# A change to a kernel

A Trainium2 kernel in raw Bass. Each change is traced through the code before it is run; then its result is given, and at the end why.

## The inputs

From the reference program:

~~~python
kernel_name = 'mk_xattn_ffn_d2_seqx_r4_0936c1'
~~~

The reference program's inputs, by name, type and shape:

~~~text
x: float32 [4, 512, 512]
ctx_2048: float32 [4, 1601, 512]
mask_BxS2_ik0: int32 [4, 1601]
L0_xattn_wq: float32 [512, 512]
L0_xattn_bq: float32 [512]
L0_xattn_wkv: float32 [1024, 512]
L0_xattn_bkv: float32 [1024]
L0_xattn_wp: float32 [512, 512]
L0_xattn_bp: float32 [512]
L0_ffn_W1: float32 [2048, 512]
L0_ffn_W2: float32 [512, 2048]
L1_xattn_Wq: float32 [512, 512]
L1_xattn_bq: float32 [512]
L1_xattn_Wk: float32 [512, 512]
L1_xattn_bk: float32 [512]
L1_xattn_Wv: float32 [512, 512]
L1_xattn_bv: float32 [512]
L1_xattn_Wo: float32 [512, 512]
L1_xattn_bo: float32 [512]
L1_xattn_ln_gamma: float32 [512]
L1_xattn_ln_beta: float32 [512]
L1_xattn_residual_scale: float32 []
L1_ffn_W_up: float32 [512, 512]
L1_ffn_W_down: float32 [512, 512]
L1_ffn_W_gate: float32 [8, 512]
L1_ffn_W_expert: float32 [512, 512]
~~~

## The kernel

This version passes the check below. Parts that the changes do not touch are left out, as marked.

~~~python
from contextlib import ExitStack
import concourse.bass as bass
from concourse import mybir
F32 = mybir.dt.float32
F32R = mybir.dt.float32r
BF16 = mybir.dt.bfloat16
I32 = mybir.dt.int32
ALU = mybir.AluOpType
ACT = mybir.ActivationFunctionType
AX = mybir.AxisListType
P = 128
B, S, D, T, H, FF, NE = 4, 512, 512, 1601, 16, 2048, 8
DH = D // H
KT = D // P
RT = S // P
HPG = P // DH
NG = H // HPG
TT = -(-T // P)
TP = T + T % 2
TROWS = [min(P, T - P * i) for i in range(TT)]
KCH = [(0, 402), (402, 400), (802, 400), (1202, 400)]
MCH, MW, MV = [0, 400, 800, 1200], 402, 401
FT = FF // P
MAGIC = 12582912.0
ROOT = float(DH) ** 0.5
EPS = 1e-5
class Lane:
    def __init__(self, engine, sem):
        self.e, self.sem, self.n, self.seen = engine, sem, 0, {}
    def wait(self, *tokens):
        for t in tokens:
            if t is not None and self.seen.get(id(t[0]), 0) < t[1]:
                self.e.wait_ge(t[0], t[1])
                self.seen[id(t[0])] = t[1]
    def mark(self, instruction):
        instruction.then_inc(self.sem, 1)
        self.n += 1
        return self.sem, self.n
class Core:
    def __init__(self, nc, stack):
        self.nc = nc
        sem = lambda name: stack.enter_context(nc.semaphore(name))
        self.pe = Lane(nc.tensor, sem("pe_done"))
        self.act = Lane(nc.scalar, sem("act_done"))
        self.dve = Lane(nc.vector, sem("dve_done"))
        self.pool = Lane(nc.gpsimd, sem("pool_done"))
        self.sp = Lane(nc.sync, None)
        self.lanes = (self.pe, self.act, self.dve, self.pool, self.sp)
        self.dma_sems = [sem(f"dma_{i}") for i in range(24)]
        self.dma_count = {}
    def dma(self, k, dst, src, *tokens, lane=None):
        lane = lane or self.sp
        lane.wait(*tokens)
        dst, src = (x.bitcast(F32) if x.dtype == F32R else x for x in (dst, src))
        lane.e.dma_start(dst, src).then_inc(self.dma_sems[k], 16)
        self.dma_count[k] = self.dma_count.get(k, 0) + 16
        return self.dma_sems[k], self.dma_count[k]
    def fence(self):
        for k, n in self.dma_count.items():
            self.sp.wait((self.dma_sems[k], n))
        for lane in self.lanes[:4]:
            if lane.n:
                lane.wait((lane.sem, lane.n))
        self.nc.all_engine_barrier()
        for lane in self.lanes[:4]:
            if lane.n:
                lane.e.sem_clear(lane.sem)
        for k in self.dma_count:
            self.sp.e.sem_clear(self.dma_sems[k])
        self.nc.all_engine_barrier()
        for lane in self.lanes:
            lane.n, lane.seen = 0, {}
        self.dma_count = {}
class Ring:
    def __init__(self, buffers):
        self.buffers, self.free, self.at = buffers, [()] * len(buffers), -1
    def next(self):
        self.at = (self.at + 1) % len(self.buffers)
        return self.at, self.buffers[self.at]
    def reset(self):
        self.free, self.at = [()] * len(self.buffers), -1
def at(dram, i):
    if isinstance(i, int):
        return dram[i]
    names = "abcdef"[:len(dram.shape) - 1]
    return dram[bass.ds(i, 1)].rearrange(f"o {' '.join(names)} -> (o {names[0]}) {' '.join(names[1:])}")
def f32(ap):
    return ap.bitcast(F32)
def build(nc, a, out):
    stack = ExitStack()
    with stack:
        core = Core(nc, stack)
        pe, act, dve, pool, sp = core.lanes
        V, A, M, G = nc.vector, nc.scalar, nc.tensor, nc.gpsimd
        psum = stack.enter_context(nc.psum_tensor("psum", [P, 8, 512], F32))
        bank = lambda i: psum[:, i, :]
        banks = Ring([bank(i) for i in range(8)])
        def sbuf(scope, name, shape, dt=F32):
            return scope.enter_context(nc.sbuf_tensor(name, shape, dt))
        ident = sbuf(stack, "ident", [P, P])
        minus_half = sbuf(stack, "minus_half", [P, RT])
        def scratch(name, shape, dt=F32):
            return nc.dram_tensor(name, shape, dt).ap()
        k_hi = [scratch(f"k_hi{n}", (B * NG, P, TP)) for n in range(2)]
        k_lo = [scratch(f"k_lo{n}", (B * NG, P, TP)) for n in range(2)]
        v_rows = [scratch(f"v_rows{n}", (B, TT * P, D)) for n in range(2)]
        q_hi = [scratch(f"q_hi{n}", (B * NG, P, S)) for n in range(2)]
        q_lo = [scratch(f"q_lo{n}", (B * NG, P, S)) for n in range(2)]
        o_t = [scratch(f"o_t{n}", (B * NG, P, S)) for n in range(2)]
        x_mid = [scratch(f"x_mid{n}", (B, S, D)) for n in range(3)]
        x_in = a["x"]
        t0 = pool.mark(G.memset(ident[:], 0.0))
        pool.wait(t0)
        pool.mark(G.affine_select(out=ident[:], in_=ident[:], compare_op=ALU.not_equal, fill=1.0,
                                  base=0, pattern=[[-1, P]], channel_multiplier=1))
        dve.mark(V.memset(minus_half[:], -0.5))
        core.fence()
        def split(hi, lo, src, *tokens):
            act.wait(*tokens)
            h = act.mark(A.activation(hi, src, ACT.Copy))
            dve.wait(h, *tokens)
            return dve.mark(V.tensor_tensor(lo, src, f32(hi), ALU.subtract))
        def load_split_weight(scope, name, dram, stage, width):
            n = dram.shape[0] // P
# ... lines 125 to 134 left out
            return hi, lo, done
        def products(dst, terms, *tokens):
            pe.wait(*tokens)
            for n, (lhs, rhs) in enumerate(terms):
                m = M.matmul(dst, lhs, rhs, start=(n == 0), stop=(n == len(terms) - 1))
            return pe.mark(m)
        def three(l_hi, l_lo, r_hi, r_lo):
            return [(l_hi, r_hi), (l_hi, r_lo), (l_lo, r_hi)]
        def layer_norm(rows, normed, small, *tokens):
# ... lines 144 to 151 left out
            s = dve.mark(V.tensor_scalar(ve[:], mv[:, :, 1], EPS, None, ALU.add))
            pool.wait(s)
            s = pool.mark(G.tensor_tensor(r[:], ve[:], minus_half[:], ALU.pow))
            dve.wait(s)
# ... lines 156 to 167 left out
        def norm_small(scope, tag):
            return (sbuf(scope, f"stats_{tag}", [P, RT, 6]), sbuf(scope, f"mv_{tag}", [P, RT, 2]),
                    sbuf(scope, f"ve_{tag}", [P, RT]), sbuf(scope, f"r_{tag}", [P, RT]),
                    sbuf(scope, f"t_{tag}", [P, RT]))
        def quantise(rows, scale, recip, *tokens):
            dve.wait(*tokens)
            s = dve.mark(V.tensor_reduce(scale[:], rows[:], AX.X, ALU.max, apply_absolute_value=True))
# ... lines 175 to 186 left out
        def transposed(rows, use, *tokens):
            for k in range(KT):
                i, dst = banks.next()
                pe.wait(*banks.free[i], *tokens)
                for r in range(RT):
                    m = M.transpose(dst[:, r * P:(r + 1) * P], rows[:, r, k * P:(k + 1) * P], ident[:])
                banks.free[i] = (use(k, dst, pe.mark(m)),)
            return banks.free[i][0]
        def load_rows(k, dst, dram, i, *tokens):
            return core.dma(k, dst[:], at(dram, i).rearrange("(r p) d -> p r d", p=P), *tokens)
        def store_rows(k, dram, i, src, *tokens):
            return core.dma(k, at(dram, i).rearrange("(r p) d -> p r d", p=P), src[:], *tokens)
        def quantised_weight(scope, name, dram, stage_rows):
            wt = sbuf(scope, f"{name}_t", [P, KT, D], BF16)
            scale = sbuf(scope, f"{name}_scale", [P, KT])
            recip = sbuf(scope, f"{name}_recip", [P, KT])
            got = core.dma(0, stage_rows[:], dram.rearrange("(r p) d -> p r d", p=P))
            q = quantise(stage_rows, scale, recip, got)
            def keep(k, src, token):
                act.wait(token)
                return act.mark(A.activation(wt[:, k, :], src, ACT.Copy))
            return wt, scale, transposed(stage_rows, keep, q)
        def row_of(dst, columns, *tokens):
            i, ps = banks.next()
            pe.wait(*banks.free[i], *tokens)
            for r in range(RT):
                m = M.matmul(ps[:, r * P:(r + 1) * P], columns[:, r:r + 1].to_broadcast([P, P]), ident[:],
                             start=True, stop=True)
            token = pe.mark(m)
            act.wait(token)
            banks.free[i] = (act.mark(A.activation(dst, ps, ACT.Copy)),)
            return banks.free[i][0]
        def start_loop():
            core.fence()
            banks.reset()
        def end_loop():
            core.fence()
            banks.reset()
        def kv_projection():
            with ExitStack() as scope:
# ... lines 227 to 245 left out
                with nc.Fori(0, B) as b:
# ... lines 247 to 256 left out
                    for n in range(2):
# ... lines 258 to 279 left out
                        for t, rows in enumerate(TROWS):
# ... lines 281 to 289 left out
                            banks.free[i] = (dve.mark(V.tensor_tensor(v_out[s][0:rows, :], ps[0:rows, :],
                                                                      bv[n][0:rows, :], ALU.add)),)
                            v_free[s] = (core.dma(6 + s, at(v_rows[n], b)[t * P:t * P + rows, :],
                                                  v_out[s][0:rows, :], *banks.free[i]),)
                    end_loop()
        def store_q(n, b, g, parts, token, s):
            core.dma(8 + s, at(q_hi[n], b * NG + g), parts[0][:], token)
            return core.dma(8 + s, at(q_lo[n], b * NG + g), parts[1][:], token)
        def q_projection_0():
            with ExitStack() as scope:
# ... lines 300 to 309 left out
                wt, w_step, _ = quantised_weight(scope, "wq0", a["wq0"], rows)
                core.dma(1, bq[:], a["bq0"])
                start_loop()
                with nc.Fori(0, B) as b:
# ... lines 314 to 317 left out
                    def keep(k, src, token):
                        act.wait(token)
                        return act.mark(A.activation(xq_t[:, k, :], src, ACT.Copy))
                    ready = transposed(normed, keep, s)
                    free = [(), ()]
                    for g in range(NG):
                        i, ps = banks.next()
                        done = products(ps, [(wt[:, k, g * P:(g + 1) * P], xq_t[:, k, :]) for k in range(KT)],
                                        ready, *banks.free[i])
# ... lines 327 to 331 left out
                        dve.wait(t)
                        h = dve.mark(V.tensor_scalar(hi[:], f[:], bq[:, g:g + 1], None, ALU.add))
                        dve.wait(h)
                        l = dve.mark(V.scalar_tensor_tensor(out=lo[:], in0=f[:], scalar=bq[:, g:g + 1],
                                                            in1=f32(hi[:]), op0=ALU.add, op1=ALU.subtract))
                        free[g % 2] = (store_q(0, b, g, (hi, lo), l, g % 2),)
                    end_loop()
        def q_projection_1():
            with ExitStack() as scope:
# ... lines 341 to 346 left out
                parts = [[sbuf(scope, f"q1_part{i}{j}", [P, S], F32R) for j in range(2)] for i in range(2)]
                stage = Ring([sbuf(scope, f"q1_stage{i}", [P, 512]) for i in range(4)])
                w_hi, w_lo, _ = load_split_weight(scope, "wq1", a["wq1_t"], stage, D)
                core.dma(5, bq[:], a["bq1"])
                start_loop()
                with nc.Fori(0, B) as b:
                    got = load_rows(0, rows, x_mid[1], b)
                    s = layer_norm(rows, normed, small, got)
                    ready = transposed(normed, lambda k, src, t: split(x_hi[:, k, :], x_lo[:, k, :], src, t), s)
                    free = [(), ()]
                    for g in range(NG):
                        i, ps = banks.next()
                        terms = []
                        for k in range(KT):
                            terms += three(w_hi[:, k, g * P:(g + 1) * P], w_lo[:, k, g * P:(g + 1) * P],
                                           x_hi[:, k, :], x_lo[:, k, :])
                        done = products(ps, terms, ready, *banks.free[i])
                        hi, lo = parts[g % 2]
                        act.wait(done, *free[g % 2])
                        h = act.mark(A.activation(hi[:], ps, ACT.Identity, bias=bq[:, g:g + 1]))
                        dve.wait(h, *free[g % 2])
                        l = dve.mark(V.scalar_tensor_tensor(out=lo[:], in0=ps, scalar=bq[:, g:g + 1],
                                                            in1=f32(hi[:]), op0=ALU.add, op1=ALU.subtract))
                        banks.free[i] = (l,)
                        free[g % 2] = (store_q(1, b, g, (hi, lo), l, g % 2),)
                    end_loop()
        def attention(n):
            first = n == 0
            NQ = 3 if first else 4
            with ExitStack() as scope:
                k_st = [sbuf(scope, f"k_st{n}{s}", [P, HPG, TP], F32R) for s in range(NG)]
                q_st = [sbuf(scope, f"q_st{n}{s}", [P, HPG, S], F32R) for s in range(NG)]
                v_st = [sbuf(scope, f"v_st{n}{s}", [P, TT, P]) for s in range(NG)]
                probs = Ring([sbuf(scope, f"probs{n}{i}", [P, HPG, S]) for i in range(2)])
                ones = sbuf(scope, f"ones{n}", [P, DH])
                acc_sb = sbuf(scope, f"acc_sb{n}", [P, S])
                den_sb = sbuf(scope, f"den_sb{n}", [P, S])
                rec = sbuf(scope, f"rec{n}", [P, S])
                o_sb = sbuf(scope, f"o_sb{n}", [P, S])
                scores = Ring([psum[:, 0:2, :], psum[:, 2:4, :]])
                small_banks = Ring([bank(4), bank(5)])
                acc, den = bank(6), bank(7)
                dve.mark(V.memset(ones[:], 1.0))
                if first:
                    neg_max = sbuf(scope, "neg_max", [P, HPG, RT, DH])
                    win_max = sbuf(scope, "win_max", [P, HPG, RT, 4])
                    max_hi = sbuf(scope, "max_hi", [P, HPG, RT], F32R)
                    dve.mark(V.memset(neg_max[:], 0.0))
                    for s in range(NG):
                        dve.mark(V.memset(f32(k_st[s][96:128, :, :]), 1.0))
                else:
                    mask_i = sbuf(scope, "mask_i", [P, B, TT], I32)
                    bound = sbuf(scope, "bound", [P, B, TT])
                    top = sbuf(scope, "top", [P, TT])
                    got = core.dma(9, mask_i[:], a["mask_t"])
                    dve.wait(got)
                    s_ = dve.mark(V.tensor_scalar(bound[:], mask_i[:], 0.5, 100.0 * ROOT, ALU.is_gt, ALU.mult))
                    dve.wait(s_)
                    dve.mark(V.tensor_scalar(bound[:], bound[:], 50.0 * ROOT, None, ALU.subtract))
                loaded = {}
                def load(s, unit, b, g, *tokens):
                    for quarter in range(NQ):
                        rows = slice(quarter * DH, (quarter + 1) * DH)
                        k_src = (k_hi, k_lo, k_hi, k_lo)[quarter][n]
                        q_src = (q_hi, q_hi, q_lo, q_lo)[quarter][n]
                        core.dma(s, k_st[s][rows, :, :], at(k_src, unit).rearrange("(j d) t -> d j t", d=DH),
                                 *tokens)
                        core.dma(s, q_st[s][rows, :, :], at(q_src, unit).rearrange("(j d) t -> d j t", d=DH))
                    v_src = at(v_rows[n], b)[:, g * P:(g + 1) * P]
                    core.dma(s, v_st[s][:, 0:TT - 1, :],
                             v_src[0:(TT - 1) * P, :].rearrange("(t p) c -> p t c", p=P))
                    loaded[s] = core.dma(s, v_st[s][0:TROWS[-1], TT - 1, :], v_src[(TT - 1) * P:T, :])
                def max_pass(s):
                    pieces, done = [], {}
                    def window(j, r, c):
                        i, ps = small_banks.next()
                        pe.wait(loaded.get(s), *small_banks.free[i])
                        m = pe.mark(M.matmul(ps[:, 0:MW], q_st[s][0:96, j, r * P:(r + 1) * P],
                                             k_st[s][0:96, j, MCH[c]:MCH[c] + MW], start=True, stop=True))
                        dve.wait(m)
                        done[j] = dve.mark(V.tensor_reduce(win_max[:, j, r, c:c + 1], ps[:, 0:MV], AX.X, ALU.max))
                        small_banks.free[i] = (done[j],)
                    def columns(j):
                        dve.wait(done[j])
                        t = dve.mark(V.tensor_reduce(neg_max[:, j, :, 0], win_max[:, j, :, :], AX.X, ALU.max,
                                                     negate=True))
                        dve.wait(t)
                        t = dve.mark(V.tensor_copy(max_hi[:, j, :], neg_max[:, j, :, 0]))
                        dve.wait(t)
                        done[j] = dve.mark(V.tensor_tensor(neg_max[:, j, :, 1], neg_max[:, j, :, 0],
                                                           f32(max_hi[:, j, :]), ALU.subtract))
                    def turn(j):
                        i, ps = small_banks.next()
                        pe.wait(done[j], *small_banks.free[i])
                        for r in range(RT):
                            m = M.matmul(ps[96:128, r * P:(r + 1) * P], neg_max[:, j, r, :], ident[:],
                                         start=True, stop=True)
                        t = pe.mark(m)
                        dve.wait(t)
                        max_ready[s] = dve.mark(V.tensor_copy(q_st[s][96:128, j, :], ps[96:128, :]))
                        small_banks.free[i] = (max_ready[s],)
                    for j in range(HPG):
                        for r in range(RT):
                            for c in range(4):
                                pieces.append(lambda j=j, r=r, c=c: window(j, r, c))
                                if j and r == 0 and c == 2:
                                    pieces.append(lambda j=j: turn(j - 1))
                        pieces.append(lambda j=j: columns(j))
                    pieces.append(lambda: None)
                    pieces.append(lambda: turn(HPG - 1))
                    return pieces
                max_ready = {}
                state = {}
                def attend(s, unit, b, pieces, spread):
                    todo = list(pieces)
                    tiles = {}
                    def score_tile(t):
                        rows = TROWS[t]
                        pi, pr = probs.next()
                        done = []
                        for pair in range(2):
                            i, ps = scores.next()
                            pe.wait(loaded.get(s), max_ready.get(s), *scores.free[i])
                            for jj in range(2):
                                j = 2 * pair + jj
                                m = M.matmul(ps[0:rows, jj, :], k_st[s][:, j, t * P:t * P + rows],
                                             q_st[s][:, j, :], start=True, stop=True)
                            m = pe.mark(m)
                            dst = pr[0:rows, 2 * pair:2 * pair + 2, :]
                            if first:
                                act.wait(m, *probs.free[pi])
                                e = act.mark(A.activation(dst, ps[0:rows], ACT.Exp, scale=1.0 / ROOT))
                                scores.free[i] = (e,)
                            else:
                                dve.wait(m, *probs.free[pi])
                                c = dve.mark(V.tensor_scalar(dst, ps[0:rows], top[0:rows, t:t + 1], -50.0 * ROOT,
                                                             ALU.min, ALU.max))
                                scores.free[i] = (c,)
                                act.wait(c)
                                e = act.mark(A.activation(dst, dst, ACT.Exp, scale=1.0 / ROOT))
                            done.append(e)
                        tiles[t] = (pi, pr, done)
                    def value_tile(t):
                        rows = TROWS[t]
                        pi, pr, done = tiles.pop(t)
                        pe.wait(*done)
                        if t == 0:
                            pe.wait(*state.get("acc_free", ()))
                        for dst, weights in ((acc, None), (den, ones)):
                            for j in range(HPG):
                                w = v_st[s][0:rows, t, j * DH:(j + 1) * DH] if weights is None else ones[0:rows, :]
                                m = M.matmul(dst[j * DH:(j + 1) * DH, :], w, pr[0:rows, j, :],
                                             start=(t == 0), stop=(t == TT - 1))
                        probs.free[pi] = (pe.mark(m),)
                        return probs.free[pi][0]
                    for t in range(TT + 1):
                        if t < TT:
                            score_tile(t)
                        quota = -(-len(todo) // max(1, TT - t)) if t >= spread else 0
                        half = quota // 2
                        for _ in range(min(half, len(todo))):
                            todo.pop(0)()
                        if t:
                            last = value_tile(t - 1)
                        for _ in range(min(quota - half, len(todo))):
                            todo.pop(0)()
                    act.wait(last, *state.get("sb_free", ()))
                    d = act.mark(A.activation(den_sb[:], den, ACT.Copy))
                    c = act.mark(A.activation(acc_sb[:], acc, ACT.Copy))
                    state["acc_free"] = (c,)
                    dve.wait(d, *state.get("sb_free", ()))
                    r = dve.mark(V.reciprocal(rec[:], den_sb[:]))
                    if not first:
                        dve.wait(r)
                        u = dve.mark(V.scalar_tensor_tensor(out=den_sb[:], in0=den_sb[:], scalar=-1.0, in1=rec[:],
                                                            op0=ALU.mult, op1=ALU.mult))
                        dve.wait(u)
                        r = dve.mark(V.scalar_tensor_tensor(out=rec[:], in0=den_sb[:], scalar=2.0 - 1e-8,
                                                            in1=rec[:], op0=ALU.add, op1=ALU.mult))
                    dve.wait(r, c, *state.get("o_free", ()))
                    o = dve.mark(V.tensor_tensor(o_sb[:], acc_sb[:], rec[:], ALU.mult))
                    state["sb_free"] = (o,)
                    state["o_free"] = (core.dma(8, at(o_t[n], unit), o_sb[:], o, lane=act if False else None),)
                    return last
                def run_all(pieces):
                    for p in pieces:
                        p()
                def batch(b, more):
                    if not first:
                        top_ready = dve.mark(V.tensor_copy(top[:], bound[:, b, :] if isinstance(b, int) else
                                                           bound[:, bass.ds(b, 1), :].rearrange("p o t -> p (o t)")))
                        dve.wait(top_ready)
                    done = {}
                    for g in range(NG):
                        ahead = g + 2
                        if ahead < NG or more:
                            nb = b if ahead < NG else b + 1
                            load(ahead % NG, nb * NG + ahead % NG, nb, ahead % NG,
                                 *((done[ahead - NG],) if ahead >= NG else ()))
                        nxt = (g + 1) % NG
                        pieces = max_pass(nxt) if first and (g + 1 < NG or more) else []
                        done[g] = attend(g, b * NG + g, b, pieces, 0)
                def reset():
                    core.fence()
                    for ring in (probs, scores, small_banks):
                        ring.reset()
                    loaded.clear()
                    max_ready.clear()
                    state.clear()
                load(0, 0, 0, 0)
                load(1, 1, 0, 1)
                if first:
                    pe.wait((dve.sem, dve.n))
                    run_all(max_pass(0))
                reset()
                with nc.Fori(0, B - 1) as b:
                    batch(b, True)
                    reset()
                batch(B - 1, False)
                reset()
                banks.reset()
        def out_projection_0():
            with ExitStack() as scope:
                o_cols = sbuf(scope, "o0_cols", [P, KT, S])
                o_rows = sbuf(scope, "o0_rows", [P, RT, D])
                rows = sbuf(scope, "o0_x", [P, RT, D])
# ... lines 573 to 579 left out
                row_of(w_row[:], w_step, (dve.sem, dve.n))
                core.dma(1, bp[:], a["bp0"].partition_broadcast(P))
                start_loop()
                with nc.Fori(0, B) as b:
                    for g in range(NG):
                        got = core.dma(0, o_cols[:, g, :], at(o_t[0], b * NG + g))
                    got_x = load_rows(1, rows, x_in, b)
                    def keep_rows(k, src, token):
                        act.wait(token)
                        return act.mark(A.activation(o_rows[:, k, :], src, ACT.Copy))
                    s = transposed(o_cols, keep_rows, got)
                    s = quantise(o_rows, step, recip, s)
                    def keep(k, src, token):
                        act.wait(token)
                        return act.mark(A.activation(oq_t[:, k, :], src, ACT.Copy))
                    ready = transposed(o_rows, keep, s)
                    for r in range(RT):
                        i, ps = banks.next()
                        done = products(ps, [(oq_t[:, k, r * P:(r + 1) * P], wt[:, k, :]) for k in range(KT)],
                                        ready, *banks.free[i])
# ... lines 600 to 603 left out
                        dve.wait(t, got_x)
                        t = dve.mark(V.tensor_tensor(y[:, r, :], y[:, r, :], bp[:], ALU.add))
                        dve.wait(t)
                        t = dve.mark(V.tensor_tensor(rows[:, r, :], rows[:, r, :], y[:, r, :], ALU.add))
                    store_rows(2, x_mid[0], b, rows, t)
                    end_loop()
        def ffn_0():
            with ExitStack() as scope:
                stage = Ring([sbuf(scope, f"f0_stage{i}", [P, 512]) for i in range(2)])
                w1_hi, w1_lo, _ = load_split_weight(scope, "w1", a["w1_t"], stage, FF)
                w2_hi, w2_lo, _ = load_split_weight(scope, "w2", a["w2_t"], stage, D)
# ... lines 615 to 622 left out
                g_lo = [sbuf(scope, f"f0_g_lo{i}", [P, S], F32R) for i in range(2)]
                hidden = Ring([bank(i) for i in range(4)])
                start_loop()
                with nc.Fori(0, B) as b:
                    got = load_rows(0, rows, x_mid[0], b)
                    s = layer_norm(rows, normed, small, got)
                    ready = transposed(normed, lambda k, src, t: split(x_hi[:, k, :], x_lo[:, k, :], src, t), s)
                    hidden.reset()
                    freed = {}
                    made = {}
                    def first_half(f):
                        i, ps = hidden.next()
                        terms = []
                        for k in range(KT):
# ... lines 637 to 639 left out
                        q, ge = code[f % 2], gelu[f % 2]
                        dve.wait(done, *freed.get(f - 2, ()))
                        t = dve.mark(V.tensor_scalar(q, ps, 10.0, -32768.0, ALU.mult, ALU.max))
                        hidden.free[i] = (t,)
                        dve.wait(t)
                        t = dve.mark(V.tensor_scalar(q, q, 32767.0, MAGIC, ALU.min, ALU.add))
                        dve.wait(t)
                        t = dve.mark(V.tensor_scalar(q, q, MAGIC, 0.1, ALU.subtract, ALU.mult))
                        act.wait(t, *freed.get(f - 2, ()))
                        t = act.mark(A.activation(ge, q, ACT.Gelu_apprx_tanh))
                        made[f] = split(g_hi[f % 2][:], g_lo[f % 2][:], ge, t, *freed.get(f - 2, ()))
                    def second_half(f):
                        pe.wait(made[f])
                        if f == 0:
                            pe.wait(ready)
                        for r in range(RT):
                            terms = three(g_hi[f % 2][:, r * P:(r + 1) * P], g_lo[f % 2][:, r * P:(r + 1) * P],
                                          w2_hi[:, f, :], w2_lo[:, f, :])
                            for m_, (lhs, rhs) in enumerate(terms):
                                m = M.matmul(bank(4 + r), lhs, rhs, start=(f == 0 and m_ == 0),
                                             stop=(f == FT - 1 and m_ == 2))
                        freed[f] = (pe.mark(m),)
                    dve.wait(ready)
                    act.wait(ready)
                    pe.wait(ready)
                    first_half(0)
                    for f in range(FT):
# ... lines 667 to 822 left out
    columns = lambda v: c(v.reshape(KT, P).T)
# ... lines 824 to 842 left out
def kernel(**inputs):
    import concourse.bacc as bacc
    from concourse.bass_utils import run_bass_kernel_spmd
    nc = bacc.Bacc("TRN2", target_bir_lowering=False, num_devices=1)
    arrays = {f"in_{k}": v for k, v in laid_out(inputs).items()}
    args = {k[3:]: nc.dram_tensor(k, v.shape, mybir.dt.from_np(v.dtype), kind="ExternalInput").ap()
            for k, v in arrays.items()}
    result = nc.dram_tensor("result", (B, S, D), F32, kind="ExternalOutput").ap()
    build(nc, args, result)
    return run_bass_kernel_spmd(nc, [arrays], core_ids=[0]).results[0]["result"]
~~~

## The check

Each version is built for the chip and then run in the instruction-level simulator with its race detector on. The run must end, and the outputs must be finite and agree with the reference within bounds. A version can fail by a data race, a semaphore race, a deadlock, NaN or inf, wrong values, a read of memory that it has not written, or a refusal by the build. The simulator fills memory that was never written with NaN and refuses most reads of bytes that still belong to an earlier tile.

## Change 1, to the kernel above

~~~diff
--- before.py
+++ after.py
@@ -23,6 +23,9 @@
 FT = FF // P
 MAGIC = 12582912.0
 ROOT = float(DH) ** 0.5
+POOLED = [0, 1, 3, 5, 7, 9, 11]
+FIRST_SUM = 2
+LAG = 2
 EPS = 1e-5
 class Lane:
     def __init__(self, engine, sem):
@@ -377,19 +380,25 @@
                 k_st = [sbuf(scope, f"k_st{n}{s}", [P, HPG, TP], F32R) for s in range(NG)]
                 q_st = [sbuf(scope, f"q_st{n}{s}", [P, HPG, S], F32R) for s in range(NG)]
                 v_st = [sbuf(scope, f"v_st{n}{s}", [P, TT, P]) for s in range(NG)]
-                probs = Ring([sbuf(scope, f"probs{n}{i}", [P, HPG, S]) for i in range(2)])
+                probs = Ring([sbuf(scope, f"probs{n}{i}", [P, HPG, S]) for i in range(3)])
+                pooled = sbuf(scope, f"pooled{n}", [P, HPG, S])
                 ones = sbuf(scope, f"ones{n}", [P, DH])
                 acc_sb = sbuf(scope, f"acc_sb{n}", [P, S])
                 den_sb = sbuf(scope, f"den_sb{n}", [P, S])
                 rec = sbuf(scope, f"rec{n}", [P, S])
                 o_sb = sbuf(scope, f"o_sb{n}", [P, S])
-                scores = Ring([psum[:, 0:2, :], psum[:, 2:4, :]])
-                small_banks = Ring([bank(4), bank(5)])
+                W = 1 if first else 2
+                if first:
+                    scores = Ring([psum[:, i:i + 1, :] for i in range(2)])
+                    windows = Ring([psum[:, 2:4, :], psum[:, 4:6, :]])
+                else:
+                    scores = Ring([psum[:, 2 * i:2 * i + 2, :] for i in range(3)])
+                    windows = Ring([])
                 acc, den = bank(6), bank(7)
                 dve.mark(V.memset(ones[:], 1.0))
                 if first:
                     neg_max = sbuf(scope, "neg_max", [P, HPG, RT, DH])
-                    win_max = sbuf(scope, "win_max", [P, HPG, RT, 4])
+                    win_max = sbuf(scope, "win_max", [P, HPG, RT, 2])
                     max_hi = sbuf(scope, "max_hi", [P, HPG, RT], F32R)
                     dve.mark(V.memset(neg_max[:], 0.0))
                     for s in range(NG):
@@ -419,97 +428,139 @@
                 def max_pass(s):
                     pieces, done = [], {}
                     def window(j, r, c):
-                        i, ps = small_banks.next()
-                        pe.wait(loaded.get(s), *small_banks.free[i])
-                        m = pe.mark(M.matmul(ps[:, 0:MW], q_st[s][0:96, j, r * P:(r + 1) * P],
-                                             k_st[s][0:96, j, MCH[c]:MCH[c] + MW], start=True, stop=True))
+                        i, ps = windows.next()
+                        pe.wait(loaded.get(s), *windows.free[i])
+                        for w in range(2):
+                            start = MCH[2 * c + w]
+                            m = M.matmul(ps[:, w, 0:MW], q_st[s][0:96, j, r * P:(r + 1) * P],
+                                         k_st[s][0:96, j, start:start + MW], start=True, stop=True)
+                        m = pe.mark(m)
                         dve.wait(m)
-                        done[j] = dve.mark(V.tensor_reduce(win_max[:, j, r, c:c + 1], ps[:, 0:MV], AX.X, ALU.max))
-                        small_banks.free[i] = (done[j],)
+                        done[j] = dve.mark(V.tensor_reduce(win_max[:, j, r, c:c + 1], ps[:, :, 0:MV], AX.XY, ALU.max))
+                        windows.free[i] = (done[j],)
                     def columns(j):
-                        dve.wait(done[j])
-                        t = dve.mark(V.tensor_reduce(neg_max[:, j, :, 0], win_max[:, j, :, :], AX.X, ALU.max,
+                        two = slice(j, j + 2)
+                        dve.wait(done[j + 1])
+                        t = dve.mark(V.tensor_reduce(neg_max[:, two, :, 0], win_max[:, two, :, :], AX.X, ALU.max,
                                                      negate=True))
                         dve.wait(t)
-                        t = dve.mark(V.tensor_copy(max_hi[:, j, :], neg_max[:, j, :, 0]))
+                        t = dve.mark(V.tensor_copy(max_hi[:, two, :], neg_max[:, two, :, 0]))
                         dve.wait(t)
-                        done[j] = dve.mark(V.tensor_tensor(neg_max[:, j, :, 1], neg_max[:, j, :, 0],
-                                                           f32(max_hi[:, j, :]), ALU.subtract))
+                        done[j] = dve.mark(V.tensor_tensor(neg_max[:, two, :, 1], neg_max[:, two, :, 0],
+                                                           f32(max_hi[:, two, :]), ALU.subtract))
                     def turn(j):
-                        i, ps = small_banks.next()
-                        pe.wait(done[j], *small_banks.free[i])
-                        for r in range(RT):
-                            m = M.matmul(ps[96:128, r * P:(r + 1) * P], neg_max[:, j, r, :], ident[:],
-                                         start=True, stop=True)
+                        i, ps = windows.next()
+                        pe.wait(done[j], *windows.free[i])
+                        for jj in range(2):
+                            for r in range(RT):
+                                m = M.matmul(ps[96:128, jj, r * P:(r + 1) * P], neg_max[:, j + jj, r, :], ident[:],
+                                             start=True, stop=True)
                         t = pe.mark(m)
                         dve.wait(t)
-                        max_ready[s] = dve.mark(V.tensor_copy(q_st[s][96:128, j, :], ps[96:128, :]))
-                        small_banks.free[i] = (max_ready[s],)
+                        max_ready[s] = dve.mark(V.tensor_copy(q_st[s][96:128, j:j + 2, :], ps[96:128, :, :]))
+                        windows.free[i] = (max_ready[s],)
                     for j in range(HPG):
                         for r in range(RT):
-                            for c in range(4):
+                            for c in range(2):
                                 pieces.append(lambda j=j, r=r, c=c: window(j, r, c))
-                                if j and r == 0 and c == 2:
-                                    pieces.append(lambda j=j: turn(j - 1))
-                        pieces.append(lambda j=j: columns(j))
+                                if j == 2 and r == 1 and c == 0:
+                                    pieces.append(lambda: turn(0))
+                        if j % 2:
+                            pieces.append(lambda j=j: columns(j - 1))
                     pieces.append(lambda: None)
-                    pieces.append(lambda: turn(HPG - 1))
+                    pieces.append(lambda: turn(2))
                     return pieces
                 max_ready = {}
                 state = {}
-                def attend(s, unit, b, pieces, spread):
+                def attend(s, unit, b, pieces):
                     todo = list(pieces)
+                    total, ticks = len(todo), 4 * TT - 4
+                    ran = [0]
                     tiles = {}
-                    def score_tile(t):
+                    def tick():
+                        ran[0] += 1
+                        while todo and (total - len(todo)) * ticks < total * ran[0]:
+                            todo.pop(0)()
+                    def begin(t):
+                        pi, pr = probs.next()
+                        tiles[t] = (pi, pr, [], probs.free[pi])
+                        probs.free[pi] = ()
+                    def score(t, j):
                         rows = TROWS[t]
-                        pi, pr = probs.next()
-                        done = []
-                        for pair in range(2):
-                            i, ps = scores.next()
-                            pe.wait(loaded.get(s), max_ready.get(s), *scores.free[i])
-                            for jj in range(2):
-                                j = 2 * pair + jj
-                                m = M.matmul(ps[0:rows, jj, :], k_st[s][:, j, t * P:t * P + rows],
-                                             q_st[s][:, j, :], start=True, stop=True)
-                            m = pe.mark(m)
-                            dst = pr[0:rows, 2 * pair:2 * pair + 2, :]
-                            if first:
-                                act.wait(m, *probs.free[pi])
-                                e = act.mark(A.activation(dst, ps[0:rows], ACT.Exp, scale=1.0 / ROOT))
-                                scores.free[i] = (e,)
-                            else:
-                                dve.wait(m, *probs.free[pi])
-                                c = dve.mark(V.tensor_scalar(dst, ps[0:rows], top[0:rows, t:t + 1], -50.0 * ROOT,
-                                                             ALU.min, ALU.max))
-                                scores.free[i] = (c,)
-                                act.wait(c)
-                                e = act.mark(A.activation(dst, dst, ACT.Exp, scale=1.0 / ROOT))
-                            done.append(e)
-                        tiles[t] = (pi, pr, done)
-                    def value_tile(t):
+                        pi, pr, done, buffer_free = tiles[t]
+                        i, ps = scores.next()
+                        pe.wait(loaded.get(s), max_ready.get(s), *scores.free[i])
+                        for w in range(W):
+                            m = M.matmul(ps[0:rows, w, :], k_st[s][:, j + w, t * P:t * P + rows],
+                                         q_st[s][:, j + w, :], start=True, stop=True)
+                        m = pe.mark(m)
+                        dst = pr[0:rows, j:j + W, :]
+                        if first:
+                            act.wait(m, *buffer_free)
+                            e = act.mark(A.activation(dst, ps[0:rows], ACT.Exp, scale=1.0 / ROOT))
+                            scores.free[i] = (e,)
+                        else:
+                            dve.wait(m, *buffer_free)
+                            c = dve.mark(V.tensor_scalar(dst, ps[0:rows], top[0:rows, t:t + 1], -50.0 * ROOT,
+                                                         ALU.min, ALU.max))
+                            scores.free[i] = (c,)
+                            act.wait(c)
+                            e = act.mark(A.activation(dst, dst, ACT.Exp, scale=1.0 / ROOT))
+                        done.append(e)
+                    def pool_sum(t):
+                        k = POOLED.index(t) if t in POOLED else 0
+                        if not k:
+                            return
+                        before = tiles[POOLED[0]] if k == 1 else None
+                        pool.wait(*tiles[t][2], state.get("pool"), *(state.get("pooled_free", ()) if k == 1 else ()))
+                        state["pool"] = pool.mark(G.tensor_tensor(pooled[:], before[1][:] if before else pooled[:],
+                                                                  tiles[t][1][:], ALU.add))
+                        probs.free[tiles[t][0]] += (state["pool"],)
+                        if before:
+                            probs.free[before[0]] += (state["pool"],)
+                    def values(t):
                         rows = TROWS[t]
-                        pi, pr, done = tiles.pop(t)
+                        pi, pr, done, _ = tiles[t]
                         pe.wait(*done)
                         if t == 0:
                             pe.wait(*state.get("acc_free", ()))
-                        for dst, weights in ((acc, None), (den, ones)):
-                            for j in range(HPG):
-                                w = v_st[s][0:rows, t, j * DH:(j + 1) * DH] if weights is None else ones[0:rows, :]
-                                m = M.matmul(dst[j * DH:(j + 1) * DH, :], w, pr[0:rows, j, :],
-                                             start=(t == 0), stop=(t == TT - 1))
-                        probs.free[pi] = (pe.mark(m),)
-                        return probs.free[pi][0]
-                    for t in range(TT + 1):
+                        for j in range(HPG):
+                            m = M.matmul(acc[j * DH:(j + 1) * DH, :], v_st[s][0:rows, t, j * DH:(j + 1) * DH],
+                                         pr[0:rows, j, :], start=(t == 0), stop=(t == TT - 1))
+                        probs.free[pi] += (pe.mark(m),)
+                    def sums(t):
+                        if t in POOLED:
+                            return None
+                        rows = TROWS[t]
+                        pi, pr, done, _ = tiles[t]
+                        for j in range(HPG):
+                            m = M.matmul(den[j * DH:(j + 1) * DH, :], ones[0:rows, :], pr[0:rows, j, :],
+                                         start=(t == FIRST_SUM), stop=False)
+                        probs.free[pi] += (pe.mark(m),)
+                    for t in range(TT + LAG):
                         if t < TT:
-                            score_tile(t)
-                        quota = -(-len(todo) // max(1, TT - t)) if t >= spread else 0
-                        half = quota // 2
-                        for _ in range(min(half, len(todo))):
-                            todo.pop(0)()
-                        if t:
-                            last = value_tile(t - 1)
-                        for _ in range(min(quota - half, len(todo))):
-                            todo.pop(0)()
+                            begin(t)
+                            for j in range(0, HPG // 2, W):
+                                score(t, j)
+                            tick()
+                        if t >= LAG:
+                            values(t - LAG)
+                            tick()
+                        if t < TT:
+                            for j in range(HPG // 2, HPG, W):
+                                score(t, j)
+                            pool_sum(t)
+                            tick()
+                        if t >= LAG:
+                            sums(t - LAG)
+                            tick()
+                    while todo:
+                        todo.pop(0)()
+                    pe.wait(state["pool"])
+                    for j in range(HPG):
+                        m = M.matmul(den[j * DH:(j + 1) * DH, :], ones[:], pooled[:, j, :], start=False, stop=True)
+                    last = pe.mark(m)
+                    state["pooled_free"] = (last,)
                     act.wait(last, *state.get("sb_free", ()))
                     d = act.mark(A.activation(den_sb[:], den, ACT.Copy))
                     c = act.mark(A.activation(acc_sb[:], acc, ACT.Copy))
@@ -526,7 +577,7 @@
                     dve.wait(r, c, *state.get("o_free", ()))
                     o = dve.mark(V.tensor_tensor(o_sb[:], acc_sb[:], rec[:], ALU.mult))
                     state["sb_free"] = (o,)
-                    state["o_free"] = (core.dma(8, at(o_t[n], unit), o_sb[:], o, lane=act if False else None),)
+                    state["o_free"] = (core.dma(8, at(o_t[n], unit), o_sb[:], o),)
                     return last
                 def run_all(pieces):
                     for p in pieces:
@@ -545,10 +596,10 @@
                                  *((done[ahead - NG],) if ahead >= NG else ()))
                         nxt = (g + 1) % NG
                         pieces = max_pass(nxt) if first and (g + 1 < NG or more) else []
-                        done[g] = attend(g, b * NG + g, b, pieces, 0)
+                        done[g] = attend(g, b * NG + g, b, pieces)
                 def reset():
                     core.fence()
-                    for ring in (probs, scores, small_banks):
+                    for ring in (probs, scores, windows):
                         ring.reset()
                     loaded.clear()
                     max_ready.clear()
~~~

### Trace

1. Hunks in order.
 - Constants `POOLED = [0, 1, 3, 5, 7, 9, 11]`, `FIRST_SUM = 2`, `LAG = 2`.
 - `probs` grows from 2 to 3 slots, and a new SBUF buffer `pooled` appears. In the first attention `scores` becomes banks 0 and 1 singly and `windows` becomes pairs 2-3 and 4-5. In the second, `scores` is pairs 0-1, 2-3, 4-5 and `windows` is empty. `win_max` shrinks to 2 columns.
 - `max_pass`: two windows per reduction with `AX.XY`; `columns` and `turn` take two heads at a time.
 - `attend`: split into `begin`, `score`, `pool_sum`, `values`, `sums`, `tick`; GpSimd adds seven tiles into `pooled`; `den` gets six tile sums plus one sum of `pooled`.
 - The o_t store loses a `lane` argument that was always None; the `attend` call and `reset` follow the new names.

2. Space. DH=32, HPG=4, NG=4, TT=13, TP=1602. Bytes per partition: k_st 4×25632=102528; q_st 4×8192=32768; v_st 4×6656=26624; probs 3×8192=24576; pooled 8192; ones 128; four 2048 buffers 8192; neg_max 2048, win_max 128, max_hi 64; ident and minus_half 528. The sum is 205776. The Trainium skill's SBUF page gives about 208 KiB usable, so about 7,000 bytes remain. The second attention swaps 2240 bytes for 468 and is smaller. Space holds.

3. PSUM banks. The first attention uses 0,1 / 2-5 / 6 / 7, the second 0-5 / 6 / 7. No overlap. Each matmul writes inside one bank: 402 or 512 fp32 columns at most.

4. `window`. Trip (0,0,0): starts 0 and 400 into banks 2 and 3; c=1: starts 800 and 1200 into banks 4 and 5, the last ending at 1602 = TP. The reduction reads `ps[:, :, 0:MV]`, [128,2,401], all written, and yields [128,1]. Valid keys 0..1600 are all covered. VectorE has one PSUM input spanning two banks, as the second attention's two-bank `tensor_scalar` already does. The third window waits on `windows.free[i]`, which is the reduction's token. Closed.

5. Does `columns(0)` read unfinished `win_max`? It follows j=1 and waits `done[j + 1]`, the newest DVE count there, so head 0's reductions are covered. The max, the rounded copy and the residue each have `dve.wait(t)` between them. `done[0]` then becomes the residue's token, and later windows touch only `done[2]`, `done[3]`.

6. `turn(0)` is queued after window(2,1,0), when `done[0]` is final. Eight matmuls fill `ps[96:128, jj, ...]` over two banks; disjoint 128-column parts make the repeated bit clears harmless. The copy [32,2,512] goes to `q_st[s][96:128, j:j+2, :]`, of matching shape. Could a later `columns` overwrite `neg_max` under these matmuls? DVE executed `dve.wait(t)` for them first. Could the copy overwrite query rows still read by old scores? Those are earlier PE matmuls, and the tensor engine page says matmuls complete in program order, so `t` covers them.

7. Pieces: 32 windows + 2 columns + 2 turns + one None = 37. The loop gives 26+26=52 ticks against `ticks`=48, and `while todo` drains any remainder. With no pieces the loop body of `tick` does nothing. All of a pass is therefore issued before the next unit takes `max_ready.get(s)`, whose value is then the `turn(2)` token, or None behind the fence in a batch's first unit.

8. Probs slots, first unit: tiles 0,1,2 take slots 0,1,2. At t=1 `pool_sum(1)` adds its token to slots 1 and 0; at t=2 `values(0)` adds the PE token to slot 0. At t=3 `begin(3)` takes slot 0 with (pool, PE), and the first writer waits `*buffer_free`. Middle: tile 7 takes tile 4's slot at t=7; `values(4)` and `sums(4)` ran at t=6. End: tile 12 takes slot 0 from tile 9, after `values(9)` at t=11 and `pool_sum(9)` at t=9. Next unit: tile 0 takes slot 1 from tile 10, all of whose readers are recorded. Does clearing `probs.free[pi] = ()` lose a token? The old tuple is kept in `tiles[t]` and waited by every `score` of that tile.

9. Does the first pool add read tile 0 without waiting for it? It waits only `*tiles[t][2]` for t=1. Tile 0's exponentials are earlier on ACT with lower counts of the same semaphore; the engine's queue is strict FIFO per the skill's PSUM page, so reaching tile 1's count includes them. Both tiles have 128 rows, and so do 3 to 11. Tile 12, with 65 rows, is not pooled, so no unwritten row is read. Operands are F32 SBUF; GpSimd touches no PSUM.

10. `pooled` lifetimes. The t=1 add writes it whole before any read. Each later add waits `state.get("pool")`. PE waits `state["pool"]` before the last four matmuls, and the next unit's first add waits `pooled_free`, that unit's `last`. After `reset` the state is empty but the fence has waited on all lanes.

11. Denominator. `sums` runs for 2,4,6,8,10,12; tile 2 has start=True in each of the four quadrants of bank 7. The pooled matmuls have start=False and add 0,1,3,5,7,9,11. Together that is all 13 tiles once. Is `den` overwritten while ACT still copies it? `values(0)` waits `acc_free`, the token of `c`, issued after `d` on the same engine, and the first `den` write comes two trips later on PE.

12. `values` uses start at t=0 and stop at t=12 on `acc`; it waits the complete `done` list, since all four heads were scored two trips before. In the second attention W=2 gives j=0 and j=2, with ACT in place after the DVE clamp via `act.wait(c)`. `sums` needs no new wait: `values` of the same tile precedes it on PE.

13. Deadlock? Each wait names a token from an instruction already traced. PE's score waits an earlier exponential (in the second attention the DVE clamp), which waits an earlier PE or pool token, which waits earlier ACT tokens; the pool waits `pooled_free` of the previous unit. All edges point back in one issue order, so no cycle exists.

14. Loads. `done[ahead - NG]` is still `last`, now the pooled matmul, later than every PE read of that slot's keys, queries and values. The windows still wait `loaded.get(s)`. Each lane's semaphore, the pool's included, is waited and cleared in `fence`. Nothing prints `small_banks` any more in this function.

15. Weighing. The left-out projection and FFN bodies are not changed. Values differ only by summation order in the denominator. The riskiest new access is the pool's read of probabilities against slot reuse, closed by `probs.free[...] += (state["pool"],)` and `act.wait(m, *buffer_free)`. A smaller doubt is the builder's handling of `AX.XY` across two banks, where the printed shapes agree. No fault was found, so the forecast is that the version passes.

Verdict before the run: it passes the check (chance of passing: 90 in 100).

### Result

The version passed the check.

## Why change 1 passed

A near version failed with a data race:

~~~text
RaceCondition: Single-core race (core 0)
WRITE(probs00) without proper synchronization with prior op READ(probs00) which is Pool instruction #16, but this WRITE is only synchronized with Pool instructions through #15.
Prior Instruction I-2156 :  PL TensorTensor wait:S[act_done]>=8 out=[dt.float32@pooled0_set:[[2048, 128], [1, 2048]]] in=[dt.float32@probs00_set:[[2048, 128], [1, 2048]], dt.float32@probs01_set:[[2048, 128], [1, 2048]]] op=AluOpType.add  update:S[pool_done]++1
[cut]
~~~

From that version to this one (the hunks that bear on the fault; 2 others are left out):

~~~diff
--- before.py
+++ after.py
@@ -507,7 +508,18 @@
                             e = act.mark(A.activation(dst, dst, ACT.Exp, scale=1.0 / ROOT))
                         done.append(e)
+                    def pool_sum(t):
+                        k = POOLED.index(t) if t in POOLED else 0
+                        if not k:
+                            return
+                        before = tiles[POOLED[0]] if k == 1 else None
+                        pool.wait(*tiles[t][2], state.get("pool"), *(state.get("pooled_free", ()) if k == 1 else ()))
+                        state["pool"] = pool.mark(G.tensor_tensor(pooled[:], before[1][:] if before else pooled[:],
+                                                                  tiles[t][1][:], ALU.add))
+                        probs.free[tiles[t][0]] += (state["pool"],)
+                        if before:
+                            probs.free[before[0]] += (state["pool"],)
                     def values(t):
                         rows = TROWS[t]
-                        pi, pr, done = tiles[t]
+                        pi, pr, done, _ = tiles[t]
                         pe.wait(*done)
                         if t == 0:
@@ -516,24 +528,14 @@
                             m = M.matmul(acc[j * DH:(j + 1) * DH, :], v_st[s][0:rows, t, j * DH:(j + 1) * DH],
                                          pr[0:rows, j, :], start=(t == 0), stop=(t == TT - 1))
-                        probs.free[pi] = (pe.mark(m),)
-                        if t in POOLED:
-                            if t != POOLED[0]:
-                                k = POOLED.index(t)
-                                before = tiles[POOLED[0]][1] if k == 1 else pooled
-                                pool.wait(*done, state.get("pool"), *(state.get("pooled_free", ()) if k == 1 else ()))
-                                state["pool"] = pool.mark(G.tensor_tensor(pooled[:], before[:], pr[:], ALU.add))
-                                probs.free[pi] += (state["pool"],)
-                                if k == 1:
-                                    probs.free[tiles[POOLED[0]][0]] += (state["pool"],)
-                        return probs.free[pi]
+                        probs.free[pi] += (pe.mark(m),)
                     def sums(t):
                         if t in POOLED:
                             return None
                         rows = TROWS[t]
-                        pi, pr, done = tiles[t]
+                        pi, pr, done, _ = tiles[t]
                         for j in range(HPG):
                             m = M.matmul(den[j * DH:(j + 1) * DH, :], ones[0:rows, :], pr[0:rows, j, :],
                                          start=(t == FIRST_SUM), stop=False)
-                        probs.free[pi] = (pe.mark(m),)
+                        probs.free[pi] += (pe.mark(m),)
                     for t in range(TT + LAG):
                         if t < TT:
@@ -548,4 +550,5 @@
                             for j in range(HPG // 2, HPG, W):
                                 score(t, j)
+                            pool_sum(t)
                             tick()
                         if t >= LAG:
~~~

Buffer reuse is the fragile place: GpSimd's first add reads two probability buffers, tile 0's and tile 1's, so a second reader now holds them beside PE.

In the near version that add was issued inside `values(1)`, which runs at loop trip 3. `begin(3)` had already taken slot 0, and the first-half `score(3, j)` had waited only on the `probs.free[0]` left by `values(0)`, a PE token. ACT could then write `probs00` while the add read it.

The message fits: the prior op is the Pool add reading `probs00` and `probs01` after `act_done>=8` (four exponentials for each of two tiles), and the write is ordered only through Pool #15, not #16. The writing instruction is cut, so tile 3's first-half exponential is the likely one.

Now `pool_sum(t)` issues the add at trip 1 and puts its token on both slots, on tile 0's by `probs.free[before[0]] += (state["pool"],)`. `values` and `sums` append with `+=`, so `values(0)` at trip 2 does not erase it. `begin(3)` hands (pool, PE) to `act.wait(m, *buffer_free)`.

The rule, from the message: a write must be properly synchronized with every earlier read of the same bytes by another engine. The skill's overview page agrees, calling unsynchronised access to the same memory a hazard.

On a chip. No chip run of this version is shown, and a pass in the simulator leaves that open.

The trace in hindsight. The forecast was right. Step 8 decided it: it ran trips 0 to 3 and found slot 0 handed over with the pool and PE tokens; the near version's first-half scores had only the PE token. Step 9 closed the add's own reads through ACT's FIFO order. The result settles in the check the doubt left in step 15, `AX.XY` over two banks, and the room counted in step 2. Step 15's remark on left-out bodies rests on the diff not touching them.

To carry over. When a new engine reads a ring buffer, check that its read is issued, and its token stored without being overwritten, before the first write that reuses the slot collects its waits; a token appended later protects only later writes.
